# A change to a kernel

A Trainium2 kernel in raw Bass. Each change is traced through the code before it is run; then its result is given, and at the end why.

## The inputs

From the reference program:

~~~python
kernel_name = 'mk_macaron_d1_jaxref_r4_be4fd2'
~~~

The reference program's inputs, by name, type and shape:

~~~text
L0_attn_x: float32 [2, 4096, 256]
L0_attn_Wq: float32 [256, 256]
L0_attn_Wk: float32 [256, 256]
L0_attn_Wv: float32 [256, 256]
L0_attn_Wb: float32 [256, 4]
L0_attn_conv_q_w: float32 [256, 1, 4]
L0_attn_conv_k_w: float32 [256, 1, 4]
L0_attn_conv_v_w: float32 [256, 1, 4]
L0_attn_rms_w: float32 [64]
L0_attn_Wo: float32 [256, 256]
L0_ffn_gate_w: float32 [256, 8]
L0_ffn_w1: float32 [8, 256, 128]
L0_ffn_w2: float32 [8, 128, 256]
L0_ffn_w3: float32 [8, 256, 128]
~~~

## The kernel

This version passes the check below. Parts that the changes do not touch are left out, as marked.

~~~python
from contextlib import ExitStack
import concourse.bass as bass
from concourse import mybir
P = 128
B, L, DM = 2, 4096, 256
NT = B * L // P
KC = DM // P
E, HF = 8, 128
TPB = 4
TB = TPB * P
H, D, KW = 4, 64, 4
PR = H // 2
# ... lines 13 to 30 left out
def wait(eng, sem, value):
    if not (isinstance(value, int) and value <= 0):
        eng.wait_ge(sem, value)
def pass_by(eng, passed):
    eng.sem_inc(passed, 1)
def blocks_of(eng, body, count):
    body(0, 0, 0)
    body(0, 1, 1)
    with eng.Fori(1, count // 2 - 1) as i:
        body(i, 0, None)
        body(i, 1, None)
    body(count // 2 - 1, 0, count - 2)
    body(count // 2 - 1, 1, count - 1)
class Kept:
    def __init__(self, ctx, nc):
# ... lines 46 to 53 left out
        self.ident = sb("ident", [P, P])
# ... lines 55 to 67 left out
class Table:
    def __init__(self, sb):
# ... lines 70 to 73 left out
        self.fill = sb("fill", [P, 2 * E], I32)
        self.count = sb("count", [P, 2, E])
# ... lines 76 to 100 left out
    def work_out(self, dve, end, tab, past, skipped, step, ready):
        count, count_i, ntile, end1, end2, end4 = self.count, self.count_i, self.ntile, self.end1, self.end2, self.end4
        skip, rows, last_row, expert = self.skip, self.rows, self.last_row, self.expert
        dve.tensor_copy(self.fill[:], end.rearrange("p r e -> p (r e)")).then_inc(ready, 1)
        dve.tensor_tensor(count[:], end, self.first_row[:], ALU.subtract).then_inc(step, 1)
        dve.wait_ge(step, 1)
        dve.tensor_scalar(count_i[:], count[:], P - 1.0, None, ALU.add).then_inc(step, 1)
# ... lines 108 to 136 left out
    def fill_ends(self, nc, sp, r, lists, filled):
        _, ends = nc.values_load_multi_w_load_instructions(
            self.fill[0:1, r * E:(r + 1) * E], engines=[mybir.EngineType.SP], min_val=0,
# ... lines 140 to 157 left out
def ffn(nc, name, src, rows1, rows2, sums, kept, fresh, first_stage):
    ctx = ExitStack()
    with ctx:
        def sb(n, shape, dt=F32):
            return ctx.enter_context(nc.sbuf_tensor(f"{name}_{n}", shape, dt))
        def sem(n):
            return kept.semaphore(f"{name}_{n}")
        def sems(n, k):
            return [sem(f"{n}{j}") for j in range(k)]
        ident = kept.ident
        ws, raw_w, stage, tab, table = kept.ws, kept.raw_w, kept.stage, kept.tab, kept.table
        gws = sb("gws", [P, KC, E])
        before = sb("before", [P, P])
# ... lines 171 to 231 left out
        both = pt("both", [P, 2, KC, TB])
# ... lines 233 to 322 left out
        def _(pe):
            def turn_tokens(m, h):
# ... lines 325 to 327 left out
                for j in range(TPB):
                    for q in range(KC):
                        last = pe.transpose(both[:, h, q, j * P:(j + 1) * P],
                                            xb[:, m % 4, TPB * h + j, q * P:(q + 1) * P], ident[:])
                last.then_inc(xT_done, 1)
            def logits(m, h):
# ... lines 334 to 336 left out
                for j in range(TPB):
                    c = (TPB * h + j) * E
                    for q in range(KC):
                        last = pe.matmul(lg[:, c:c + E], xT[:, h, q, j * P:(j + 1) * P], gws[:, q, :],
                                         start=(h == 0 and j == 0 and q == 0), stop=(q == KC - 1),
                                         skip_group_check=True)
                last.then_inc(lg_done, 1)
            def column_sums():
                pe.wait_ge(consts, CONSTS)
                for q in range(KC):
                    last = pe.matmul(pos[:, 0:E], ones[:], gws[:, q, :], start=(q == 0), stop=(q == KC - 1),
                                     skip_group_check=True)
                last.then_inc(colsum_done, 1)
            def positions(m):
# ... lines 351 to 353 left out
                pe.matmul(pos[:, 0:2 * GB * E], before[:], choice.rearrange("p r j e -> p r (j e)"),
                          start=True, stop=False, skip_group_check=True)
                pe.matmul(pos[:, 0:2 * GB * E], ones[:],
                          upto8[:, :, GB - 1:2 * GB - 1].rearrange("p r j e -> p r (j e)"),
                          start=False, stop=True, skip_group_check=True)
                pe.matmul(pos[:, 2 * GB * E:2 * (GB + 1) * E], ones[:], upto8[:, :, 2 * GB - 1, :],
                          start=False, stop=True, skip_group_check=True).then_inc(pos_done, 1)
            def turn_rows(k):
# ... lines 362 to 366 left out
                for j in range(TPB):
                    for q in range(KC):
                        last = pe.transpose(tr[:, q, j * P:(j + 1) * P], xs[:, k % 2, j, q * P:(q + 1) * P], ident[:])
                last.then_inc(tr_done, 1)
            def up(k, experts):
# ... lines 372 to 375 left out
                for j in range(TPB):
                    for t, (a, b) in enumerate(TERMS):
                        for q in range(KC):
                            last = pe.matmul(hp[:, j, :], (xhi, xlo)[b][:, k % 2, q, j * P:(j + 1) * P],
                                             ws[:, bass.ds(experts[j], 1), a, q].rearrange("p o d -> p (o d)"),
                                             start=(j % 2 == 0 and t == 0 and q == 0), stop=(t == 2 and q == KC - 1),
                                             skip_group_check=True)
                last.then_inc(up_done, 1)
            def turn_hidden(k):
# ... lines 385 to 389 left out
                for j in range(TPB):
                    last = pe.transpose(ht[:, j * P:(j + 1) * P], hid[:, k % 2, j, :], ident[:])
                last.then_inc(hT_done, 1)
            def down(k, experts):
                pe.wait_ge(hhi_ready, k + 1)
                pe.wait_ge(hlo_ready, k + 1)
                for j in range(TPB):
                    if j % 2 == 0:
                        wait(pe, y_ready, 2 * (k - 1) + j // 2 + 1)
                    for t, (a, b) in enumerate(TERMS):
                        last = pe.matmul(yb[:, j, :], (hhi, hlo)[b][:, k % 2, j * P:(j + 1) * P],
                                         ws[:, bass.ds(experts[j], 1), a, 2].rearrange("p o d -> p (o d)"),
                                         start=(j % 2 == 0 and t == 0), stop=(t == 2), skip_group_check=True)
# ... lines 403 to 678 left out
        def _(pool):
# ... lines 680 to 705 left out
            if first_stage:
                pool.memset(mhalf[:], -0.5).then_inc(rstd_part, 1)
                pool.memset(ident[:], 0.0).then_inc(id_set, 1)
                pool.wait_ge(id_set, 1)
                pool.affine_select(out=ident[:], in_=ident[:], compare_op=ALU.not_equal, fill=1.0, base=0,
# ... lines 711 to 714 left out
                pool.affine_select(out=before[:], in_=before[:], compare_op=ALU.is_ge, fill=0.0, base=-1,
# ... lines 716 to 732 left out
def attention(nc, name, src, dst, rows1, n_dram, i_dram, kept, fresh):
# ... lines 734 to 739 left out
    with ctx:
        def sb(n, shape, dt=F32):
            return ctx.enter_context(nc.sbuf_tensor(f"{name}_{n}", shape, dt))
        def sem(n):
            return kept.semaphore(f"{name}_{n}")
        def sems(n, k):
            return [sem(f"{n}{j}") for j in range(k)]
        wqkv, wbs, wos, taps, ident = kept.wqkv, kept.wbs, kept.wos, kept.taps, kept.ident
# ... lines 748 to 808 left out
        before = sb("before", [P, P])
# ... lines 810 to 844 left out
        fr = pt("fr", [P, 3, 512])
        tp = pt("tp", [P, 2, 512])
# ... lines 847 to 850 left out
        (stats_part, stats_ready, rstd_part, factors_ready, nmr_ready, xn_ready, xT_done, xhi_ready, xlo_ready, qkv_done,
         beta_done, hist_ready, raw_ready, tap0_ready, conv_step, bth_ready, bT_done, beta_ready, silu_ready,
         turned, sq_ready, ss_ready, ktok_ready, kn_ready, rk_ready, cc_ready, vtok_ready, vn_ready) = (sem(n) for n in (
             "stats_part", "stats_ready", "rstd_part", "factors_ready", "nmr_ready", "xn_ready", "xT_done", "xhi_ready", "xlo_ready",
             "qkv_done", "beta_done", "hist_ready", "raw_ready", "tap0_ready", "conv_step", "bth_ready", "bT_done",
             "beta_ready", "silu_ready", "turned", "sq_ready", "ss_ready", "ktok_ready", "kn_ready",
             "rk_ready", "cc_ready", "vtok_ready", "vn_ready"))
# ... lines 858 to 905 left out
                    go(i, c, True, True, True, True, i + c > 0, i > 0 and c > 0)
            for i in range(2, NS // 4 - 1):
                for c in range(4):
                    go(i, c, True, True, True, True, True, True)
            for c in range(4):
                go(NS // 4 - 1, c, c < 1, c < 2, c < 3, True, True, True)
            go(NS // 4, 0, False, False, False, False, True, True)
            for c in range(1, 4):
                go(NS // 4, c, False, False, False, False, False, True)
        @block.sync
        def _(sp):
            def hold(sem, value):
                wait(sp, sem, value)
            def load_residual(st):
                m, par, _ = st
                hold(stored, 16 * (m - 1))
                hold(gT_done, m - 1)
                hold(gmv_ready, m - 1)
                sp.dma_start(xres[:, par % 2], x_v[m]).then_inc(res_loaded, 16)
            def store_result(st):
                m, par, _ = st
                hold(y_read, m + 1)
                sp.dma_start(o_v[m], xres[:, par % 2]).then_inc(stored, 16)
            def load_batch(v):
                n = v[0]
                hold(stored, 64 * (n + 1))
                hold(gscattered, 16 * GB * n)
                for s in range(2):
                    sp.dma_start(xg[:, s:GB:2, 0:DM], x2_v[n, s]).then_inc(xg_loaded, 16)
            def load_weights():
                hold(sq_ready, NS)
                for h in range(2):
                    hold(mid_done[h], NS)
                load_experts(sp, kept.stage, fresh, w_loaded)
            def spread_blocks(g):
                m, par, _ = g
                hold(nn_ready, PR * (m + 1))
                for b in range(NBK):
                    a = slice(b * SB, (b + 1) * SB)
                    sp.dma_start(n_dram[:, b].rearrange("r (i h) c -> r i (h c)", h=2),
                                 near[a, par % 2, :, :, b % 4].rearrange("p r s h t -> p (r s) (h t)")).then_inc(blocks_out, 16)
            def take_blocks(g):
                m = g[0]
                hold(blocks_out, 16 * NBK * (m + 1))
                hold(solve_step, SOLVE * m)
                sp.dma_start(small[:], n_dram.rearrange("r b g c -> (b g) r c")).then_inc(blocks_in, 16)
            def collect_inverses(g):
                m = g[0]
                hold(solve_step, SOLVE * (m + 1))
                hold(diagonal, m + 1)
                hold(i16_ready, 16 * m)
                sp.dma_start(i_dram.rearrange("b g r c -> b g (r c)"), inv[:].rearrange("p r c -> p (r c)"))\
                  .then_inc(inv_out, 16)
            def place_inverses(g):
                m = g[0]
                hold(u16_done, m)
                hold(inv_out, 16 * (m + 1))
                sp.dma_start(i16[:], i_dram.rearrange("b g r c -> (g r) b c")).then_inc(i16_ready, 16)
            def body(f, g, t, s, u, v):
                if g:
                    spread_blocks(g)
                    take_blocks(g)
                if s:
                    load_residual(s)
                if v and v[1] == 3:
                    load_batch(v)
                if s:
                    store_result(s)
                if g:
                    collect_inverses(g)
                if g:
                    place_inverses(g)
                if s and isinstance(s[0], int) and s[0] == NS - 1:
                    load_weights()
            sp.dma_start(gws[:], fresh.gate_w.rearrange("(c p) e -> p c e", p=P)).then_inc(g_loaded, 16)
            steps_of(sp, body)
            hold(stored, 16 * NS)
            sp.wait_ge(tab_ready, 1)
            kept.table.fill_ends(nc, sp, 0, rows1, filled)
            sp.wait_ge(filled, 16 * E)
# ... lines 986 to 995 stand in the diff
                                            xn[:, s, q * P:(q + 1) * P], ident[:])
                last.then_inc(xT_done, 1)
            def project(out, w, col, start):
                for k, (a, b) in enumerate(TERMS):
                    for q in range(KC):
                        last = pe.matmul(out, w[:, a, q, col], (xhi, xlo)[b][:, q, :], skip_group_check=True,
                                         start=(start and k == 0 and q == 0), stop=(k == 2 and q == KC - 1))
                return last
            def qkv(f, j):
                m = f[0]
                if j == 0:
                    pe.wait_ge(xhi_ready, m + 1)
                    pe.wait_ge(xlo_ready, m + 1)
                    wait(pe, sq_ready, m)
                    wait(pe, ktok_ready, m)
                if j == 2:
                    pe.wait_ge(bth_ready, m + 1)
                for r in range(PR):
                    last = project(fr[:, (2, 0, 1)[j], r * 2 * P:(r + 1) * 2 * P],
                                   wqkv[:, :, :, j, :], slice(r * P, (r + 1) * P), r == 0)
                last.then_inc(qkv_done, 1)
            def beta_rows(f):
                m = f[0]
                project(fr[0:H, 1, 0:2 * P], wbs, slice(0, H), True).then_inc(beta_done, 1)
            def beta_turn(f):
                m = f[0]
                pe.wait_ge(bth_ready, m + 1)
                pe.wait_ge(raw_ready, 3 * m + 2)
                for s in range(2):
                    last = pe.transpose(fr[:, 0, s * H:(s + 1) * H], bth[:, s * P:(s + 1) * P], ident[0:H, 0:H])
                last.then_inc(bT_done, 1)
            def turn_back(f):
                m, par, _ = f
                pe.wait_ge(silu_ready, 3 * (m + 1))
                pe.wait_ge(raw_ready, 3 * (m + 1))
                for s in range(2):
                    for j in range(2):
                        for r in range(PR):
                            last = pe.transpose(fr[:, 1 + s, (2 * j + r) * P:(2 * j + r + 1) * P],
                                                kq[:, par, r, s, 1 - j, :], ident[:])
                last.then_inc(turned, 1)
                pe.wait_ge(beta_ready, m + 1)
                for s in range(2):
                    for r in range(PR):
                        last = pe.transpose(fr[:, 0, (2 * s + r) * P:(2 * s + r + 1) * P], vch[:, r, s, :], ident[:])
                last.then_inc(turned, 1)
            def gram(g, q):
                m, par, _ = g
                if q == 0:
                    pe.wait_ge(silu_ready, 3 * (m + 1))
                wait(pe, gram_read, PR * m + q)
                if q == 0:
                    for s in range(2):
                        wait(pe, tu_whole[s], m - 1)
                for s in range(2):
                    for h in range(2):
                        a = slice(h * D, (h + 1) * D)
                        for c in range(2):
                            b = slice(64 * c, 64 * (c + 1))
                            pe.matmul(tp[b, h, P * s + 64 * c:P * (s + 1)], kq[a, par, q, s, 1, b], kq[a, par, q, s, 0, 64 * c:],
                                      start=(s == 0), stop=True, skip_group_check=True)
                    for h in range(2):
                        a = slice(h * D, (h + 1) * D)
                        for c in range(2):
                            b = slice(64 * c, 64 * (c + 1))
                            out = tp[b, h, 2 * P:].rearrange("p (x s t) -> p x s t", x=2, s=2)[:, 1 - c:, s]
                            keys = kq[a, par, q, s, 1].rearrange("p (x t) -> p x t", x=2)[:, 0:1 + c]
                            last = pe.matmul(out, kq[a, par, q, s, 1, b], keys,
                                             start=False, stop=True, skip_group_check=True)
                last.then_inc(gram_done, 1)
            def turn16(t):
                m = t[0]
                pe.wait_ge(gram_read, min(PR * (m + 2), PR * NS) if isinstance(m, int) else PR * (m + 2))
                pe.wait_ge(i16_ready, 16 * (m + 1))
                pe.transpose(tp[:, 0, 0:P], i16[:].rearrange("p b c -> p (b c)"), ident[:]).then_inc(t16_done, 1)
            def first_products16(t):
                m, par, _ = t
                pe.wait_ge(odd16_ready, 2 * (m + 1))
                pe.wait_ge(r32_first, 2 * (m + 1))
                for i in range(2):
                    for r in range(PR):
                        for s in range(2):
                            g = 2 * SB * (2 * r + s)
                            for b in range(2):
                                a = slice(64 * b, 64 * (b + 1))
                                last = pe.matmul(tp[g:g + 2 * SB, b, 64 * i:64 * (i + 1)],
                                                 near[a, par % 2, r, s, 2 * i].rearrange("p h t -> p (h t)"), odd16[a, i, r],
                                                 start=(i == 0), stop=True, skip_group_check=True)
                last.then_inc(x16_done, 1)
            def second_products16(t):
                m, par, _ = t
                pe.wait_ge(x16_ready, m + 1)
                for i in range(2):
                    for b in range(2):
                        c = 64 * b + 32 * i
                        for r in range(PR):
                            a = slice(64 * r, 64 * (r + 1))
                            last = pe.matmul(tp[c:c + SB, r].rearrange("p (s c) -> p s c", s=2)[:, :, P:P + 2 * SB],
                                             i16[a, 4 * b + 2 * i], x16[a, b, i], start=True, stop=True, skip_group_check=True)
                last.then_inc(u16_done, 1)
            def first_products32(t):
                m, par, _ = t
                pe.wait_ge(r32_ready, m + 1)
                for s in range(2):
                    last = pe.transpose(tp[:, 1, 192 + s * P:192 + (s + 1) * P],
                                        r32[:, s].rearrange("p s f c -> p (s f c)"), ident[:])
                last.then_inc(t32_done, 1)
            def middle_products32(t):
                m, par, _ = t
                pe.wait_ge(i32_ready, m + 1)
                for r in range(PR):
                    for j in range(2):
                        a = slice(64 * j + 32, 64 * (j + 1))
                        for s in range(2):
                            last = pe.matmul(tp[64 * s:64 * (s + 1), j, 64 * r:64 * (r + 1)],
                                             near[a, par % 2, r, s, 0:2].rearrange("p b h t -> p (b h t)"),
                                             r32[a, r, s].rearrange("p f c -> p (f c)"), start=(r == 0), stop=True,
                                             skip_group_check=True)
# ... lines 1114 to 1119 stand in the diff
                        a = slice(64 * s, 64 * (s + 1))
                        for j in range(2):
                            last = pe.matmul(tp[64 * j:64 * (j + 1), s, P + 64 * r:P + 64 * (r + 1)], i32[a, r, j],
                                             x32[a, j, r].rearrange("p (f h c) -> p h f c", f=2, h=2), start=(r == 0),
                                             stop=True, skip_group_check=True)
                last.then_inc(u32_done, 1)
            def first_products64(t):
                m, par, _ = t
                tu = inverses[par % 2]
                pe.wait_ge(tu_part, 4 * (m + 1))
                pe.wait_ge(tu_ready, 2 * (m + 1))
                for h in range(H):
                    for s in range(2):
                        pe.matmul(tp[64 * s:64 * s + 64, 0, h * 64:(h + 1) * 64], tu[0:64, h // 2, s, h % 2, 0:64],
                                  ident[0:64, 0:64], start=(h == 0), stop=True, skip_group_check=True)
                        last = pe.matmul(tp[64 * s:64 * s + 64, 1, h * 64:(h + 1) * 64],
                                         far[64:128, par % 2, h // 2, s, h % 2],
                                         tu[64:128, h // 2, s, h % 2, P // 2:], start=(h == 0), stop=True,
                                         skip_group_check=True)
                last.then_inc(tx_done, 1)
            def second_products64(t):
                m, par, _ = t
                pe.wait_ge(tx_ready, m + 1)
                for h in range(H):
                    for s in range(2):
                        a = slice(64 * s, 64 * (s + 1))
                        last = pe.matmul(tp[0:64, s, h * 64:(h + 1) * 64], tt[a, h], x64[a, h],
                                         start=(h == 0), stop=True, skip_group_check=True)
                last.then_inc(u64_done, 1)
            def column_sums():
                pe.wait_ge(g_set, 3)
                pe.wait_ge(g_loaded, 16)
                for q in range(KC):
                    last = pe.matmul(sc[:, 1, 0:E], ones[:], gws[:, q, :], start=(q == 0), stop=(q == KC - 1),
                                     skip_group_check=True)
                last.then_inc(colsum_done, 1)
            def gate_turn(u):
                m, par, _ = u
                pe.wait_ge(y_read, m + 1)
                for s in range(2):
                    pe.wait_ge(s_ready[s], m + 3 if not isinstance(m, int) else min(m + 3, NS + 1))
                for q in range(KC):
                    for s in range(2):
                        last = pe.transpose(sc[:, 0, (2 * q + s) * P:(2 * q + s + 1) * P],
                                            xres[:, par % 2, s, q * P:(q + 1) * P], ident[:])
                last.then_inc(gT_done, 1)
            def gate_products(u, v):
                m = u[0]
                pe.wait_ge(gT_ready, m + 1)
                wait(pe, glg_read, m)
                if v and v[1] == 0:
                    pe.wait_ge(grow_part, ROWS * v[0] + 2)
                for s in range(2):
                    for q in range(KC):
                        for c in range(2):
                            a = s * P + c * 64
                            last = pe.matmul(sc[64 * c:64 * (c + 1), 1, s * E:(s + 1) * E], gT[:, q, a:a + 64], gws[:, q, :],
                                             start=(s == 0 and q == 0), stop=(q == KC - 1), skip_group_check=True)
                last.then_inc(glg_done, 1)
            def positions(v, u):
                n = v[0]
                pe.wait_ge(gmask_ready, n + 1)
                if u is None:
                    pe.wait_ge(glg_read, NS)
                a, b = 2 * E + 2 * GB * E, 2 * E + 2 * (GB + 1) * E
                pe.matmul(sc[:, 1, 2 * E:a], before[:], choice.rearrange("p r j e -> p r (j e)"),
                          start=u is None, stop=False, skip_group_check=True)
                pe.matmul(sc[:, 1, 2 * E:a], ones[:], upto8[:, :, GB - 1:2 * GB - 1].rearrange("p r j e -> p r (j e)"),
                          start=False, stop=True, skip_group_check=True)
                pe.matmul(sc[:, 1, a:b], ones[:], upto8[:, :, 2 * GB - 1, :],
                          start=False, stop=True, skip_group_check=True).then_inc(gpos_done, 1)
            def state_in(st, v):
                m, par, _ = st
                if isinstance(m, int) and m == 0:
                    pe.wait_ge(colsum_ready, 1)
                for s in range(2):
                    pe.wait_ge(s_ready[s], m + 1)
                    if s == 1:
                        wait(pe, glg_read, m - 1)
                        if v and v[1] == 0:
                            pe.wait_ge(grow_part, ROWS * v[0] + 2)
                    for r in range(PR):
                        last = pe.matmul(sc[:, s, r * P:(r + 1) * P], kq[:, par, r, s, 1, :], state[:, s, r, :],
                                         start=(r == 0), stop=True, skip_group_check=True)
                    last.then_inc(ks_done[s], 1)
            def out_in(st):
                m, par, _ = st
                wait(pe, y_read, m)
                for s in range(2):
                    for r in range(PR):
                        pe.matmul(ob[:, s * DM + r * P:s * DM + (r + 1) * P], kq[:, par, r, s, 0, :],
                                  state[:, s, r, :], start=(s == 0 and r == 0), stop=False, skip_group_check=True)
            def mids(st):
                m, par, _ = st
                for s in range(2):
                    pe.wait_ge(r_ready[s], m + 1)
                    pe.wait_ge(tu_whole[s], m + 1)
                    for h in range(H):
                        d = slice(h * D, (h + 1) * D)
                        for c in range(2):
                            a = slice(c * D, (c + 1) * D)
                            last = pe.matmul(sc[a, s, d], inverses[par % 2][:, h // 2, s, h % 2, a], vn[:, par, s, d],
                                             start=(h == 0), stop=True, skip_group_check=True)
                    last.then_inc(mid_done[s], 1)
            def state_out(st):
                m, par, _ = st
                for s in range(2):
                    pe.wait_ge(mid_ready[s], m + 1)
                    for r in range(PR):
                        for c in range(2):
                            h = 2 * r + c
                            last = pe.matmul(sc[c * D:(c + 1) * D, s, r * D:(r + 1) * D],
                                             ktok[:, par, s, h * D:(h + 1) * D], mid[:, s, h, :],
                                             start=(r == 0), stop=True, skip_group_check=True)
                    last.then_inc(ds_done[s], 1)
            def outputs(st):
                m, par, _ = st
                for s in range(2):
                    pe.wait_ge(mid_ready[s], m + 1)
                    for h in range(H):
                        for c in range(2):
                            a = slice(c * D, (c + 1) * D)
                            last = pe.matmul(ob[a, s * DM + h * D:s * DM + (h + 1) * D], at[:, par, s, h, a],
                                             mid[:, s, h, :], start=False, stop=True, skip_group_check=True)
                last.then_inc(o_done, 1)
            def out_turn(st):
                m = st[0]
                pe.wait_ge(on_ready, m + 1)
                for r in range(PR):
                    for s in range(2):
                        last = pe.transpose(ob[:, (2 * r + s) * P:(2 * r + s + 1) * P],
                                            on[:, s, r * P:(r + 1) * P], ident[:])
                last.then_inc(oT_done, 1)
            def out_project(st):
                m = st[0]
                pe.wait_ge(oT_ready, m + 1)
                for s in range(2):
                    for r in range(PR):
                        last = pe.matmul(ob[:, s * DM:(s + 1) * DM], oT[:, r, s, :], wos[:, r, :],
                                         start=(s == 0 and r == 0), stop=(r == PR - 1), skip_group_check=True)
                last.then_inc(y_done, 1)
            def body(f, g, t, s, u, v):
                if g:
                    if isinstance(g[0], int) and g[0] == 0:
                        pe.wait_ge(masks, 1)
                        pe.wait_ge(zeroed, 1 + ZEROED)
                    gram(g, 0)
                if f:
                    x_turn(f)
                if s:
                    out_in(s)
                    state_in(s, v)
                if g:
                    gram(g, 1)
                if f:
                    qkv(f, 0)
                if s:
                    mids(s)
                    outputs(s)
                if t:
                    turn16(t)
                    first_products16(t)
                if f:
                    qkv(f, 1)
                    beta_rows(f)
                if s:
                    state_out(s)
                if t:
                    second_products16(t)
                if f:
                    qkv(f, 2)
                if u:
                    gate_turn(u)
                if t:
                    first_products32(t)
                    middle_products32(t)
                if s:
                    out_turn(s)
                if f:
                    beta_turn(f)
                if t:
                    second_products32(t)
                if s:
                    out_project(s)
                if t and isinstance(t[0], int) and t[0] == 0:
                    column_sums()
                if t:
                    first_products64(t)
                if u:
                    gate_products(u, v)
                if v and v[1] == 3:
                    positions(v, u)
                if t:
                    second_products64(t)
                if f:
                    turn_back(f)
            steps_of(pe, body)
        @block.vector
        def _(dve):
            def norm_stats(f):
                m, par, turn = f
                dve.wait_ge(x_loaded[par % 2], 16 * (turn + 1))
                wait(dve, xn_ready, m)
                for s in range(2):
                    dve.bn_stats(stats[:, s, :], xin[:, par % 2, s, :]).then_inc(stats_part, 1)
                dve.wait_ge(stats_part, 2 * (m + 1))
                for s in range(2):
                    last = dve.bn_aggr(mv[:, s, :], stats[:, s, :])
                last.then_inc(stats_ready, 1)
                wait(dve, factors_ready, m)
                dve.wait_ge(stats_ready, m + 1)
                dve.tensor_scalar(var_eps, mv[:, :, 1], EPS, None, ALU.add).then_inc(rstd_part, 1)
            def norm_shift(f):
                m, par, turn = f
                dve.wait_ge(factors_ready, m + 1)
                wait(dve, xn_ready, m)
                dve.scalar_tensor_tensor(nmr[:], mv[:, :, 0], -1.0, rstd, ALU.mult, ALU.mult).then_inc(nmr_ready, 1)
            def x_low(f):
                m = f[0]
                dve.wait_ge(xhi_ready, m + 1)
                dve.tensor_tensor(xlo[:].rearrange("p c t -> p (c t)"), fr[:, 0, :],
                                  xhi[:].rearrange("p c t -> p (c t)").bitcast(F32), ALU.subtract).then_inc(xlo_ready, 1)
            def conv(f, j, *at_taps):
                m = f[0]
                for tap in at_taps:
                    for r in range(PR):
                        n = 6 * j + 2 * (tap - 1) + r
                        if tap == 1:
                            dve.wait_ge(tap0_ready, 6 * m + 2 * j + r + 1)
                        else:
                            dve.wait_ge(conv_step, 18 * m + n - 1)
                        dve.scalar_tensor_tensor(acc[:, j, r], raw[:, j, r, :, tap:tap + P],
                                                 taps[:, j, r, tap:tap + 1], acc[:, j, r], ALU.mult, ALU.add)\
                           .then_inc(conv_step, 1)
            def betas(f):
                m = f[0]
                dve.wait_ge(bT_done, m + 1)
                wait(dve, cc_ready, m)
                dve.tensor_scalar(beta[:].rearrange("p s h -> p (s h)"), fr[:, 0, 0:2 * H], 0.5, 0.5, ALU.mult,
                                  ALU.add).then_inc(beta_ready, 1)
            def norms(f):
                m, par, _ = f
                dve.wait_ge(sq_ready, m + 1)
                wait(dve, factors_ready, m + 1)
                wait(dve, cc_ready, m)
                dve.tensor_reduce(ss[:, par].rearrange("p s j h -> p (s j h)"),
                                  sq.rearrange("p s j (h d) -> p (s j h) d", d=D), AX.X, ALU.add).then_inc(ss_ready, 1)
                dve.wait_ge(ss_ready, m + 1)
                dve.reciprocal(rk[:], ss[:, par, :, 0, :]).then_inc(rk_ready, 1)
                dve.wait_ge(rk_ready, m + 1)
                dve.wait_ge(beta_ready, m + 1)
                shape = [P, 2, 4, H]
                dve.tensor_tensor(cc[:, par], beta[:].unsqueeze(2).broadcast_to(shape), rk[:].unsqueeze(2).broadcast_to(shape),
                                  ALU.mult).then_inc(cc_ready, 1)
            def gram_out(g, q):
                m, par, _ = g
                dve.wait_ge(gram_done, PR * m + q + 1)
                if q == 0:
                    dve.wait_ge(cc_ready, m + 1)
                two = slice(2 * q, 2 * q + 2)
                dve.tensor_tensor(near[:, par % 2, q].rearrange("p s b h t -> p (s b) h t"),
                                  tp[:, :, 3 * P:].rearrange("p h (i t) -> p i h t", t=SB),
                                  cc[:, par].rearrange("p s b h -> p (s b) h")[:, :, two].unsqueeze(3)
                                  .broadcast_to([P, 8, 2, SB]), ALU.mult).then_inc(nn_ready, 1)
                a = slice(64, 128)
                dve.tensor_tensor(far[a, par % 2, q], tp[a, :, 2 * P:3 * P].rearrange("p h (s t) -> p s h t", s=2),
                                  cc[a, par, :, 0, two].unsqueeze(3).broadcast_to([64, 2, 2, 64]), ALU.mult)
                dve.tensor_tensor(at[:, par, :, two, :], tp[:, :, 0:2 * P].rearrange("p h (s t) -> p s h t", s=2),
# ... lines 1388 to 1394 left out
            def first_out16(t):
                m, par, _ = t
                dve.wait_ge(x16_done, m + 1)
                dve.tensor_tensor(x16[:], tp[:, :, 0:P].rearrange("p b (i c) -> p b i c", i=2),
                                  own16[:].unsqueeze(1).unsqueeze(1).broadcast_to([P, 2, 2, 64]), ALU.mult)\
                   .then_inc(x16_ready, 1)
            def second_out16(t):
# ... lines 1402 to 1404 left out
                dve.scalar_tensor_tensor(second, tp[:].rearrange("p r (s c) -> p (r s) c", s=2)[:, :, P:P + 2 * SB],
                                         odd_even[:, 2:3], second, ALU.mult, ALU.add)\
                   .then_inc(r32_ready, 1)
            def first_out32(t):
                m, par, _ = t
                dve.wait_ge(x32_done, m + 1)
                dve.tensor_tensor(x32[:], tp[:, :, 0:P].rearrange("p j (s c) -> p j s c", s=2),
# ... lines 1412 to 1573 left out
            def clear_buffers():
                for s in range(2):
                    dve.memset(state[:, s], 0.0).then_inc(s_ready[s], 1)
                for buf in (i32[:], *inverses, tp[:]):
# ... lines 1578 to 1665 left out
        def _(act):
# ... lines 1667 to 1679 left out
            def x_high(f):
# ... lines 1681 to 1683 left out
                act.activation(xhi[:].rearrange("p c t -> p (c t)"), fr[:, 0, :], ACT.Copy).then_inc(xhi_ready, 1)
# ... lines 1685 to 1691 left out
            def raw_out(f, j):
# ... lines 1693 to 1695 left out
                act.activation(raw[:, j].rearrange("p r s t -> p (r s) t")[:, :, KW - 1:],
                               fr[:, (2, 0, 1)[j], :].rearrange("p (g t) -> p g t", t=P), ACT.Copy).then_inc(raw_ready, 1)
            def tap0(f, j):
                m = f[0]
                act.wait_ge(raw_ready, 3 * m + j + 1)
# ... lines 1701 to 1705 left out
            def beta_tanh(f):
# ... lines 1707 to 1709 left out
                act.activation(bth[:], fr[0:H, 1, 0:2 * P], ACT.Tanh, scale=0.5).then_inc(bth_ready, 1)
# ... lines 1711 to 1718 left out
            def squares(f):
# ... lines 1720 to 1722 left out
                act.activation(sq.rearrange("p s j d -> p s (j d)"), fr[:, 1:3, :], ACT.Square).then_inc(sq_ready, 1)
                wait(act, ds_done[1], m - 3)
                act.activation(ktok[:, par], fr[:, 1:3, 0:DM], ACT.Copy).then_inc(ktok_ready, 1)
                act.wait_ge(turned, 2 * (m + 1))
                wait(act, vn_ready, m)
                act.activation(vtok[:], fr[:, 0, :], ACT.Copy).then_inc(vtok_ready, 1)
            def turned_rows(t):
# ... lines 1730 to 1732 left out
                for i in range(2):
                    act.activation(odd16[:, i].rearrange("p r c -> p (r c)"), tp[:, 0, 0:P], ACT.Copy,
                                   scale=odd_even[:, 4 + i:5 + i]).then_inc(odd16_ready, 1)
                for i in range(2):
                    act.activation(r32[:, :, :, i].rearrange("p r s c -> p (r s) c"),
                                   tp[:, 0, 0:P].rearrange("p (i c) -> p i c", c=2 * SB), ACT.Copy,
# ... lines 1739 to 1749 left out
            def inverses32(t):
                m = t[0]
                act.wait_ge(t32_done, m + 1)
                act.activation(i32[:, :, :, 0:32],
                               tp[:, 1, 192:192 + 2 * P].rearrange("p (s b t) -> p s b t", s=2, t=32)[:, :, 0:4:2], ACT.Copy, scale=-1.0)\
                   .then_inc(i32_ready, 1)
            def second_out32(t):
# ... lines 1757 to 1761 left out
                for j in range(2):
                    first, second = slice(64 * j, 64 * j + 32), slice(64 * j + 32, 64 * j + 64)
                    act.copy(tu[first].rearrange("p r s h t -> p s r h t")[:, :, :, :, second],
                             tp[first, :, P:2 * P].rearrange("p s (r h c) -> p s r h c", r=2, h=2))\
                        .then_inc(tu_ready, 1)
            def second_out64(t):
# ... lines 1768 to 1770 left out
                for s in range(2):
                    act.activation(inverses[par % 2][half, :, s, :, P // 2:],
                                   tp[half, s, 0:2 * P].rearrange("p (r h t) -> p r h t", r=PR, h=2), ACT.Copy, scale=-1.0)\
                        .then_inc(tu_whole[s], 1)
            def first_out64(t):
                m = t[0]
                act.wait_ge(tx_done, m + 1)
                act.activation(tt[:].rearrange("p h t -> p (h t)"), tp[:, 0, 0:2 * P], ACT.Copy)
                act.activation(x64.rearrange("p h t -> p (h t)"), tp[:, 1, 0:2 * P], ACT.Copy).then_inc(tx_ready, 1)
# ... lines 1780 to 1863 left out
        def _(pool):
            count = [0]
            def link(ins):
                count[0] += 1
                ins.then_inc(mask_step, 1)
                pool.wait_ge(mask_step, count[0])
            def select(view, pattern, base, mult, op=ALU.is_ge, fill=0.0):
                link(pool.affine_select(out=view, in_=view, compare_op=op, fill=fill, base=base, pattern=pattern,
# ... lines 1872 to 1921 left out
            pool.affine_select(out=before[:], in_=before[:], compare_op=ALU.is_ge, fill=0.0, base=-1,
# ... lines 1923 to 1951 left out
            def values(f):
                m, par, _ = f
                pool.wait_ge(kn_ready, m + 1)
                pool.wait_ge(vtok_ready, m + 1)
# ... lines 1956 to 2049 left out
~~~

## The check

Each version is built for the chip and then run in the instruction-level simulator with its race detector on. The run must end, and the outputs must be finite and agree with the reference within bounds. A version can fail by a data race, a semaphore race, a deadlock, NaN or inf, wrong values, a read of memory that it has not written, or a refusal by the build. The simulator fills memory that was never written with NaN and refuses most reads of bytes that still belong to an earlier tile.

## Change 1, to the kernel above

~~~diff
--- before.py
+++ after.py
@@ -986,10 +986,14 @@
             hold(gscattered, 16 * NT)
         @block.tensor
         def _(pe):
+            def keep_busy(out, count):
+                for _ in range(count):
+                    pe.matmul(out, ident[:], ident[:], start=True, stop=True, skip_group_check=True)
             def x_turn(f):
                 m = f[0]
+                wait(pe, vtok_ready, m)
+                keep_busy(fr[:, 0, 0:P], 3)
                 pe.wait_ge(xn_ready, m + 1)
-                wait(pe, vtok_ready, m)
                 for q in range(KC):
                     for s in range(2):
                         last = pe.transpose(fr[:, 0, (2 * q + s) * P:(2 * q + s + 1) * P],
@@ -1114,6 +1118,7 @@
                 last.then_inc(x32_done, 1)
             def second_products32(t):
                 m, par, _ = t
+                keep_busy(tp[:, 0, 2 * P:3 * P], 4)
                 pe.wait_ge(x32_ready, m + 1)
                 for r in range(PR):
                     for s in range(2):
~~~

### Trace

1. Hunks.
 - Hunk 1a adds `keep_busy(out, count)`: fp32 matmuls of `ident` by `ident`, `start=True, stop=True`, with no wait and no increment.
 - Hunk 1b: `x_turn` moves `wait(pe, vtok_ready, m)` above the `xn_ready` wait and puts 3 matmuls into `fr[:, 0, 0:P]` between them.
 - Hunk 2: `second_products32` puts 4 matmuls into `tp[:, 0, 2 * P:3 * P]` before `pe.wait_ge(x32_ready, m + 1)`.

2. Legality. `ident` is `[P, P]` in SBUF with 128 partitions, and each output is 128 fp32 columns (512 bytes) inside one 2 KiB bank. For `tp`, `[P, 2, 512]` fp32 makes `tp[:, 0]` one bank, columns 256..383. TensorE may write PSUM. No space grows and no semaphore count changes.

3. Is `ident` written before its first read at m = 0? `ident = kept.ident` is filled under `if first_stage:` in `ffn`, whose PE code already reads it in `turn_tokens`. Order between the stages themselves sits in lines not printed. The new matmuls come before the `xn_ready` wait, so at m = 0 they lean on that order; nothing printed contradicts it.

4. Does the `fr` bank 0 write meet a reader? At m = 1, `vtok_ready` >= 1 means `act.activation(vtok[:], fr[:, 0, :], ...)` for chunk 0 has finished. Earlier readers of that bank are older: `x_high` and `x_low` precede `qkv(f, 0)` through `xhi_ready` and `xlo_ready`, the j = 1 copy is covered by `raw_ready`, and the `betas` read by `beta_ready` before the value transposes. The same holds for a middle m = 10 and for the last m. The dummies land before the real transposes on the same queue, and the skill's TensorE page says matmuls complete in program order, so the real data wins. The moved wait closes this hunk. Swapping two waits adds no cycle, as both preceded the transposes already.

5. Are the bytes of `tp[:, 0, 256:384]` live at hunk 2? Their gram contents are read by `gram_out`, and `turn16` waits `gram_read` at `PR * (m + 2)`, e.g. 4 at m = 0, which covers the gram of chunk m + 1. The 32-column slices at 128 and 384 from `second_products16` do not lie there. `first_products32` writes bank 1 only. The next products write columns 128..255. So no live value is overwritten.

6. Do the cleared bits spoil `second_products32`? Its `start=(r == 0)` opens fresh on each bank and half, and r = 1 goes to other columns. The dummies precede them in order. Values are unaffected.

7. Who uses bank 0 of `tp` at that moment? `middle_products32` ends with `last.then_inc(x32_done, 1)`. On that, DVE runs `first_out32`: `dve.wait_ge(x32_done, m + 1)`, then reads `tp[:, :, 0:P]`, which includes bank 0, columns 0..127, all partitions. Its completion is what `x32_ready` announces. The dummies stand before that wait, write the same bank on all four quadrants, and clear its bits.

8. Does any other wait order them? Between the two on PE come `out_turn(s)`, waiting `on_ready`, and `beta_turn(f)`, waiting `bth_ready` and `raw_ready`. The last two are increments of ACT copies out of `fr`, and `bth_ready` was already awaited by `qkv(f, 2)`, before `first_products32`; neither follows `first_out32`. The producer of `on_ready` is not printed. The tail call `c < 1, c < 2, c < 3, True` shows `s` one chunk behind `t`, so t = 0 runs with no `s`, and `out_turn` is then absent. On that trip nothing printed orders the DVE read against the dummies.

9. Do disjoint columns excuse it? The PSUM page says any pairing of TensorE write with VectorE read on one bank and quadrant raises a collision, even at disjoint columns. The kernel guards by bank elsewhere: `gate_products` writes `sc[:, 1]` columns 0..15 yet waits `grow_part`, and `positions` with `start` set waits `glg_read` though its columns begin at 2E. Columns 256..383 are therefore no protection from the read at 0..127.

10. Timing at m = 0: `x32_done` releases DVE while PE goes through 4 transposes of `beta_turn` (only 2, when `f` alone is present) and then four 128-column fp32 matmuls. Correction: `beta_turn` has 2 transposes in every case. The windows are close, and no semaphore separates them.

11. Weighing. Hunk 1 closes on the moved `vtok_ready` wait, apart from unprinted stage order. Hunk 2 leaves a PE write into a bank that DVE is released to read. No hang or wrong byte precedes it. The forecast is a data race, as a PSUM bank conflict between `keep_busy` and `first_out32`. The remaining doubt is whether unseen lines order the pair or the detector judges by bytes alone.

Verdict before the run: it fails with a data race (chance of passing: 20 in 100).

### Result

The version failed with a data race.

~~~text
PsumBankConflict: PSUM bank conflict (core 0): DVE READ(attn_tp) and the earlier PE WRITE(attn_tp) both use PSUM bank 3, partitions 0-31, and nothing orders them: the earlier instruction is PE instruction #2290 and engine DVE is only synchronized with PE instructions through #2284.
Prior Instruction I-13344 :  PE Matmult out=[dt.float32@attn_tp_set+256:[[1024, 128], [1, 128]]] in=[dt.float32@ident_set:[[128, 128], [1, 128]], dt.float32@ident_set:[[128, 128], [1, 128]]] start_tensor_calc=True stop_tensor_calc=True tile_size=(128, 128) tile_position=(0, 0) 
Current Instruction I-22267 : DVE TensorTensor wait:S[attn_x32_done]>=1 out=[dt.float32@attn_x32_set:[[256, 128], [1, 256]]] in=[dt.float32@attn_tp_set:[[1024, 128], [512, 2], [1, 128]], dt.float32@attn_own32_set:[[64, 128], [0, 2], [0, 2], [1, 64]]] op=AluOpType.mult  update:S[attn_x32_ready]++1
~~~

## Trying a fix

Step 7 found it. PE #2290, writing `attn_tp+256`, is hunk 2's `keep_busy`; the DVE reader released by `attn_x32_done>=1` is `first_out32`, synchronized only through PE #2284. Both use bank 3, partitions 0-31. The dummies belong before `middle_products32`, where bank 0 of `tp` is idle.

~~~diff
--- before.py
+++ after.py
@@ -1107,4 +1107,5 @@
             def middle_products32(t):
                 m, par, _ = t
+                keep_busy(tp[:, 0, 2 * P:3 * P], 4)
                 pe.wait_ge(i32_ready, m + 1)
                 for r in range(PR):
@@ -1119,5 +1120,4 @@
             def second_products32(t):
                 m, par, _ = t
-                keep_busy(tp[:, 0, 2 * P:3 * P], 4)
                 pe.wait_ge(x32_ready, m + 1)
                 for r in range(PR):
~~~

The dummies now follow the `r32_ready` wait and precede the products that raise `x32_done`, so `first_out32` is ordered after them. Meanwhile `inverses32` reads only `tp[:, 1]`. Earlier bank 0 readers are covered by `gram_read`, `x16_ready` and `r32_ready`. Columns 256..383 hold nothing live, and no wait or count changes. A left-out reader of bank 0, or a later fault in `x_turn`, is the remaining risk. Chance of passing: 86 in 100.

The patched version passed the check.

The pass confirms that the new place is free of conflict in the simulator; the patched version was not run on a chip. The patch cures the fault by moving the write, with no added wait. It gives up the filler during the `x32_ready` wait: the dummies now precede the `i32_ready` wait. The forecast's list of covered readers omits `turned_rows`, whose first reads `odd16_ready` covers. The signal of its second reads, into `r32`, and the increment of `gram_read` stand in left-out lines, so the printed code alone does not close that list.

## Why change 1 failed

Ordering is owed per bank and quadrant, by the PSUM page and the message, so disjoint columns do not excuse the pair. Before the change, PE issued no write to `tp` between raising `x32_done` and passing the `x32_ready` wait; `out_turn` and `beta_turn` write `ob` and `fr`.

A chip would be exposed too: by that page an overlapping pair raises `PSUM_COLLISION` and mostly corrupts the read. Whether the two overlap in time there was not run.

The trace in hindsight. The forecast before the run was right, and by the real cause: step 7 found the pair, step 8 showed that no printed wait orders it when t = 0, and step 9 closed the escape through disjoint columns.

Step 10 says "4 transposes of `beta_turn`"; the loop is `for s in range(2)` with one transpose each, so 2, as the step itself then corrects. Its "windows are close" was a guess. Step 8 calls the producers of `bth_ready` and `raw_ready` both ACT copies; `bth_ready` comes from the `ACT.Tanh` in `beta_tanh`, which leaves the argument as it was.

The failing run settles step 11's doubt: no unseen line orders the pair, and the detector judges by bank. Steps 3, 5, 7, 8 and 9 leaned on left-out lines, for stage order, for the increments of `gram_read` and `x32_ready`, for the producer of `on_ready`, and for the readers behind `grow_part` and `glg_read`. The patched version keeps the `x_turn` dummies, so in the simulator steps 3 and 4 hold.

To carry over. When filler matmuls are added to a PSUM bank, list every other engine released to read or write any column of that bank, in the quadrants that the filler writes, whose access PE has not yet awaited. Check that a wait that follows that access stands before the filler, or that the filler stands before the signal that releases the access.
